# A change to a kernel

A Trainium2 kernel in raw Bass. Each change is traced through the code before it is run; then its result is given, and at the end why.

## The inputs

From the reference program:

~~~python
kernel_name = 'mk_sandwich_d1_jaxref_r8_9905da'
_drawn_inputs = setup_inputs
def setup_inputs(seed: int=0):
    np.random.seed(seed)
    _w = jnp.asarray
    def _L0_attn_setup():
        import jax, jax.numpy as jnp
        import numpy as np
        B, N, D = (8, 256, 128)
        key = jax.random.key(seed)
        k1, k2, k3, k4 = jax.random.split(key, 4)
        data = jax.random.normal(k1, (B, N, D), dtype=jnp.float32)
        W1 = jax.random.normal(k2, (1, D), dtype=jnp.float32) * 0.02
        b1 = jnp.zeros((D,), dtype=jnp.float32)
        W2 = jax.random.normal(k3, (2 * D, D), dtype=jnp.float32) * 0.02
        return {'data': data, 'W1': W1, 'b1': b1, 'W2': W2}
    _L0_attn_in = _L0_attn_setup()
    def _L0_ffn_setup():
        import jax, jax.numpy as jnp
        import numpy as np
        D_IN, D_HID = (128, 512)
        def _ternary(key, shape):
            return jax.random.randint(key, shape, -1, 2).astype(jnp.float32)
        def _tlin(x, w, s):
            return jnp.einsum('bsi,oi->bso', x, w) * s
        key = jax.random.key(seed)
        ks = jax.random.split(key, 12)
        inv = lambda fan: 1.0 / np.sqrt(fan).astype(np.float32)
        return {'x': jax.random.normal(ks[0], (4, 256, D_IN), dtype=jnp.float32), 'w1_w': _ternary(ks[1], (D_HID, D_IN)), 'w1_s': jax.random.uniform(ks[2], (D_HID,), dtype=jnp.float32) * inv(D_IN), 'w2_w': _ternary(ks[3], (D_HID, D_IN)), 'w2_s': jax.random.uniform(ks[4], (D_HID,), dtype=jnp.float32) * inv(D_IN), 'h1_w': _ternary(ks[5], (D_HID, D_HID)), 'h1_s': jax.random.uniform(ks[6], (D_HID,), dtype=jnp.float32) * inv(D_HID), 'h2_w': _ternary(ks[7], (D_HID, D_HID)), 'h2_s': jax.random.uniform(ks[8], (D_HID,), dtype=jnp.float32) * inv(D_HID), 'w3_w': _ternary(ks[9], (D_IN, D_HID)), 'w3_s': jax.random.uniform(ks[10], (D_IN,), dtype=jnp.float32) * inv(D_HID)}
    _L0_ffn_in = _L0_ffn_setup()
    _d = {'L0_attn_data': _L0_attn_in['data'], 'L0_attn_W1': _L0_attn_in['W1'], 'L0_attn_b1': _L0_attn_in['b1'], 'L0_attn_W2': _L0_attn_in['W2'], 'L0_ffn_w1_w': _L0_ffn_in['w1_w'], 'L0_ffn_w1_s': _L0_ffn_in['w1_s'], 'L0_ffn_w2_w': _L0_ffn_in['w2_w'], 'L0_ffn_w2_s': _L0_ffn_in['w2_s'], 'L0_ffn_h1_w': _L0_ffn_in['h1_w'], 'L0_ffn_h1_s': _L0_ffn_in['h1_s'], 'L0_ffn_h2_w': _L0_ffn_in['h2_w'], 'L0_ffn_h2_s': _L0_ffn_in['h2_s'], 'L0_ffn_w3_w': _L0_ffn_in['w3_w'], 'L0_ffn_w3_s': _L0_ffn_in['w3_s']}
    _x0 = _d['L0_attn_data']
    _d['L0_attn_data'] = jax.random.normal(jax.random.fold_in(jax.random.key(seed), 1), (2, 1024, 128), dtype=_x0.dtype)
    del _x0
    return _d
def setup_inputs(seed=0):
    import zlib
    import numpy as np
    out = dict(_drawn_inputs(seed))
    spreads = {'L0_attn_b1': (0.0, 0.269)}
    factors = {}
    for name, (base, spread) in spreads.items():
        noise = np.random.default_rng([zlib.crc32(name.encode()), seed]).standard_normal(out[name].shape)
        drawn = base * np.exp(spread * noise) if base else spread * noise
        out[name] = jnp.asarray(drawn.astype(out[name].dtype))
    for name, factor in factors.items():
        out[name] = (out[name] * factor).astype(out[name].dtype)
    return out
~~~

## The kernel

This version passes the check below. Parts that the changes do not touch are left out, as marked.

~~~python
from contextlib import ExitStack
import concourse.bass as bass
from concourse import mybir
ALU = mybir.AluOpType
ACT = mybir.ActivationFunctionType
AX = mybir.AxisListType
F32 = mybir.dt.float32
F16 = mybir.dt.float16
I32 = mybir.dt.int32
P = 128
EPS = 1e-5
MIN_SQ = 1e-12
N_SCALE = 256.0
W_SCALE = 64.0
LO_SCALE = 2048.0
GT = 4
GW = GT * P
def build(nc, data, identity, cols, attn_w, up_w, h1_w, h2_w, w3_w, s3_row, out):
    D = data.shape[1]
    HID = w3_w.shape[0]
    assert D == P
    M = HID // P
    G = data.shape[0] // GW
    BG = 2
    B = G // BG
    BT = BG * GT
    BW = BG * GW
    units = []
    for i in range(BT):
        for half in range(2):
# ... lines 31 to 33 left out
    NU = len(units)
    NA = NU - 1
    R = 8
    NS = 2 * HID // 512 + 2 * M + M * D // 512
    x_dram = data.rearrange("(g p t) d -> g p t d", p=P, t=GT)
    out_dram = out.rearrange("(g p t) d -> g p t d", p=P, t=GT)
    with ExitStack() as ctx:
        def sb(name, shape, dt=F32):
            return ctx.enter_context(nc.sbuf_tensor(name, shape, dt))
        def sem(name):
            return ctx.enter_context(nc.semaphore(name))
        x = sb("x", [P, G, GT, D])
        x1 = sb("x1", [P, G, GT, D])
        ident = sb("ident", [P, P])
        ones = sb("ones", [P, P])
# ... lines 49 to 52 left out
        wf = sb("wf", [P, NS * 512])
        w_hi = sb("w_hi", [P, NS * 512], F16)
        w_his = sb("w_his", [P, NS * 512], F16)
        w_lo = sb("w_lo", [P, NS * 512], F16)
# ... lines 57 to 60 left out
        aw = sb("aw", [P, 2 * D])
        aw_hi = sb("aw_hi", [P, 2 * D], F16)
        aw_lo = sb("aw_lo", [P, 2 * D], F16)
# ... lines 64 to 72 left out
        nrm = sb("nrm", [P, G, GT, D])
        neg_mean = sb("neg_mean", [P, 4, G, GT])
        n_hi = sb("n_hi", [P, G * GW], F16)
        n_lo = sb("n_lo", [P, G * GW], F16)
        junk = sb("junk", [P, 2, 1024], F16)
        relu = sb("relu", [P, R, 512])
        rows = sb("rows", [P, B, 2, BT])
        row = sb("row", [P, B, BT])
        acc = sb("acc", [P, B, BW])
        z_abs = sb("z_abs", [P, 2, GW])
        z_pos = sb("z_pos", [P, 2, GW])
        sp = sb("sp", [P, 2, GW])
# ... lines 85 to 98 left out
        ps_row = ctx.enter_context(nc.psum_tensor("ps_row", [P, 2, 512], F32))
        ps_two = ctx.enter_context(nc.psum_tensor("ps_two", [P, 2, 512], F32))
        ps_up = ctx.enter_context(nc.psum_tensor("ps_up", [P, 4, 512], F32))
# ... lines 102 to 104 left out
        ones_set = sem("ones_set")
        sums_zeroed = sem("sums_zeroed")
# ... lines 107 to 114 left out
        n_rows_vec = sem("n_rows_vec")
        n_rows_pool = sem("n_rows_pool")
        nT_ready = sem("nT_ready")
        n_hi_ready = sem("n_hi_ready")
        n_lo_ready = sem("n_lo_ready")
        sim_ready = sem("sim_ready")
        relu_done = sem("relu_done")
        acc_done = sem("acc_done")
        row_ready = sem("row_ready")
        count_ready = sem("count_ready")
        z_read = sem("z_read")
# ... lines 126 to 131 left out
        y_done = sem("y_done")
# ... lines 133 to 136 left out
        aw_hi_ready = sem("aw_hi_ready")
        aw_lo_ready = sem("aw_lo_ready")
        w_hi_ready = sem("w_hi_ready")
        w_his_ready = sem("w_his_ready")
        w_lo_up_ready = sem("w_lo_up_ready")
# ... lines 142 to 162 left out
        off_hid = [2 * HID, 2 * HID + M * HID]
# ... lines 164 to 175 left out
        HU = 2 * BG * M
        def hid_turn(n):
            return n + n // HU * BG
        def down_turn(g):
            return HU * (g // BG + 1) + g
        def turn_read(turn):
            b, k = divmod(turn, HU + BG)
            return (gelu_done, b * HU + k + 1) if k < HU else (down_read, b * BG + k - HU + 1)
        def acc_count(n):
            b, u = divmod(n, NU)
            return b * NA + min(u + 1, NA)
        UH = sum(i < GT for i, _, _, _ in units)
        def attn_bank(g, second):
            return ps_up[:, 2 * second + g] if g < BG else ps_row[:, g % BG]
        block = ctx.enter_context(nc.Block())
        @block.sync
        def _(sync):
            sync.dma_start(x[:, 0], x_dram[0]).then_inc(x_in[0], 16)
            sync.dma_start(x[:, 1], x_dram[1]).then_inc(x_in[1], 16)
            sync.dma_start(ident[:], identity).then_inc(ident_in, 16)
            sync.dma_start(aw[:].rearrange("p (k n) -> p k n", k=2), attn_w).then_inc(aw_in, 16)
            sync.dma_start(wf[:, 0:off_hid[0]], up_w).then_inc(up_in, 16)
            sync.dma_start(x[:, 2], x_dram[2]).then_inc(x_in[2], 16)
            sync.dma_start(x[:, 3], x_dram[3]).then_inc(x_in[3], 16)
            sync.dma_start(col[:], cols).then_inc(cols_in, 16)
            for off, w, s in ((off_hid[0], h1_w, h1_in), (off_hid[1], h2_w, h2_in)):
                sync.dma_start(wf[:, off:off + M * HID].rearrange("p (k n) -> p k n", k=M),
                               w.rearrange("(k p) n -> p k n", p=P)).then_inc(s, 16)
            sync.dma_start(wf[:, off_w3:off_w3 + M * D].rearrange("p (k n) -> p k n", k=M),
                           w3_w.rearrange("(k p) n -> p k n", p=P)).then_inc(w3_in, 16)
            sync.dma_start(s3b[:], s3_row.partition_broadcast(P)).then_inc(s3_in, 16)
            for g in range(G):
                sync.wait_ge(out_ready, g + 1)
                sync.dma_start(out_dram[g], x1[:, g]).then_inc(out_stored, 16)
            sync.wait_ge(out_stored, 16 * G)
        @block.gpsimd
        def _(pool):
            steps = [0]
            def step(ins):
                steps[0] += 1
                ins.then_inc(pool_step, 1)
                return steps[0]
            def row_length(g):
                pool.wait_ge(pow0_ready, g + 1)
                s = step(nc.gpsimd.tensor_tensor(gq[:, g], pow0[:, g, 0:GT], pow0[:, g, GT:2 * GT], ALU.mult))
                pool.wait_ge(pool_step, s)
                nc.gpsimd.tensor_tensor(gq[:, g], gq[:, g], base0[:, g, 0:GT], ALU.mult).then_inc(gq_ready, 1)
# ... lines 223 to 232 left out
            def n_rows(g):
                pool.wait_ge(pow0_ready, g + 1)
                normalise(0, g, x[:, g], nrm[:, g], pow0[:, g, 0:GT], n_rows_pool)
            def norm1(g):
                pool.wait_ge(base_ready[1], g + 1)
                normalise(1, g, y2[:, g % 2], y[:, g % 2], rstd[:, 0, g], norm_ready[1])
            def norm2(g):
                pool.wait_ge(base_ready[2], g + 1)
                pool.wait_ge(nT_ready, g + 1)
                normalise(2, g, x1[:, g], nrm[:, g], rstd[:, 1, g], norm_ready[2])
# ... lines 243 to 245 left out
            def weight_lo(i):
                n, c = slices[i]
                pool.wait_ge(blocks[n][2], 16)
                if i >= 2:
                    pool.wait_ge(w_lo_ready, i - 1)
                nc.gpsimd.tensor_scalar(w64[:, i % 2], wf[:, c:c + 512], W_SCALE, 0.0,
                                        ALU.mult, ALU.add).then_inc(w64_ready, 1)
                pool.wait_ge(w64_ready, i + 1)
                pool.wait_ge(w_hi_ready, n + 1)
                nc.gpsimd.tensor_tensor(w_lo[:, c:c + 512], w64[:, i % 2], w_hi[:, c:c + 512],
                                        ALU.subtract).then_inc(w_lo_ready, 1)
            def softplus_hi(g):
                pool.wait_ge(sp_ready, g + 1)
                nc.gpsimd.tensor_scalar(sp_hi[:, g % 2], sp[:, g % 2], 1.0, 0.0,
                                        ALU.mult, ALU.add).then_inc(sp_hi_ready, 1)
            def up_hi(g):
                for m in range(M):
                    n = M * g + m
                    pool.wait_ge(gate_done, n + 1)
                    nc.gpsimd.tensor_scalar(ho_hi[:, g % BG, m], gate_f[:, n % 2], 1.0 / LO_SCALE, 0.0,
                                            ALU.mult, ALU.add).then_inc(up_hi_ready, 1)
            nc.gpsimd.memset(ones[:], 1.0).then_inc(ones_set, 1)
            nc.gpsimd.memset(rows[:], 0.0).then_inc(sums_zeroed, 1)
            for b in range(B):
                nc.gpsimd.memset(acc[:, b, 0:P], 0.0).then_inc(sums_zeroed, 1)
            pool.wait_ge(pool_step, step(nc.gpsimd.memset(neg_half[:], -0.5)))
            row_length(0)
            row_length(1)
            n_rows(2)
            n_rows(3)
            row_length(2)
            row_length(3)
            for i in range(M):
                weight_lo(i)
            softplus_hi(0)
            softplus_hi(1)
            norm1(0)
            norm1(1)
            norm2(0)
            norm2(1)
            up_hi(0)
            weight_lo(M)
            weight_lo(M + 1)
            up_hi(1)
            for i in range(M + 2, len(slices)):
                weight_lo(i)
            softplus_hi(2)
            softplus_hi(3)
            norm1(2)
            norm1(3)
            norm2(2)
            norm2(3)
            norm3(0)
# ... lines 299 to 304 left out
        def _(act):
            steps = [0]
            def step(ins):
                steps[0] += 1
                ins.then_inc(act_step, 1)
                return steps[0]
            def root(g):
                act.wait_ge(base_ready[0], g + 1)
                nc.scalar.activation(root0[:, g], base0[:, g], ACT.Sqrt).then_inc(root_ready, 1)
            def squares(i):
                c, w, made = parts[i]
                if i == 0:
                    act.wait_ge(w_lo_up_ready, 1)
                else:
                    act.wait_ge(w_lo_ready, made)
                if i >= 2:
                    act.wait_ge(lo_sq_ready, i - 1)
                nc.scalar.activation(junk[:, i % 2, 0:w], w_lo[:, c:c + w], ACT.Square,
                                     accum_out=lo_sq[:, i:i + 1]).then_inc(lo_sq_ready, 1)
            def n_high(g):
                act.wait_ge(nT_ready, g + 1)
                nc.scalar.copy(n_hi[:, g * GW:(g + 1) * GW], ps_row[:, g % 2]).then_inc(n_hi_ready, 1)
            def relu_sums(b, us):
                for u in us:
                    i, half, _, w = units[u]
                    n = b * NU + u
                    act.wait_ge(sim_ready, n + 1)
                    if n >= R:
                        act.wait_ge(acc_done, acc_count(n - R))
                        act.wait_ge(relu_done, n - R + 1)
                    elif n == 0:
                        act.wait_ge(sums_zeroed, 1)
                    nc.scalar.activation(relu[:, n % R, 0:w], ps_two[:, n % 2, 0:w], ACT.Relu,
                                         accum_out=rows[:, b, half, i:i + 1]).then_inc(relu_done, 1)
            def softplus(g):
                act.wait_ge(count_ready, g + 1)
                act.wait_ge(colk_ready, 1)
                if g >= 2:
                    act.wait_ge(sp_ready, g - 1)
                w1c, b1c = colk[:, 4 * M:4 * M + 1], col[:, 4 * M + 1:4 * M + 2]
                z = z_abs[:, g % 2]
                s = step(nc.scalar.activation(z, ps_row[:, g % 2], ACT.Abs, bias=b1c, scale=w1c))
                nc.scalar.activation(z_pos[:, g % 2], ps_row[:, g % 2], ACT.Relu, bias=b1c,
                                     scale=w1c).then_inc(z_read, 1)
                act.wait_ge(act_step, s)
                s = step(nc.scalar.activation(z, z, ACT.Exp, scale=-1.0))
                act.wait_ge(act_step, s)
                nc.scalar.activation(z, z, ACT.Ln, bias=1.0).then_inc(softplus_log, 1)
            def a_high(g):
                act.wait_ge(aT_ready, g + 1)
                nc.scalar.copy(a_hi[:, g], ps_row[:, g % 2]).then_inc(a_hi_ready, 1)
            def silu(g):
                for m in range(M):
                    n = M * g + m
                    act.wait_ge(up_ready, 2 * n + 1)
                    if n >= 2:
                        act.wait_ge(gate_done, n - 1)
                    nc.scalar.activation(silu_f[:, n % 2], ps_up[:, 2 * (m % 2)], ACT.Silu,
                                         scale=colk[:, m:m + 1]).then_inc(silu_done, 1)
            def gelu(layer, g):
                dst = (he_hi, ho_hi)[layer]
                scale = colk[:, (2 + layer) * M:(3 + layer) * M]
                for m in range(M):
                    n = hid_index(layer, g, m)
                    src = ps_two[:, hid_turn(n) % 2]
                    act.wait_ge(hid_ready, n + 1)
                    nc.scalar.activation(dst[:, g % BG, m], src, ACT.Gelu,
                                         scale=scale[:, m:m + 1]).then_inc(hid_hi_ready, 1)
                    if n >= 4:
                        act.wait_ge(hid_lo_ready, n - 3)
                    nc.scalar.activation(gelu_f[:, n % 4], src, ACT.Gelu,
                                         scale=scale[:, m:m + 1]).then_inc(gelu_done, 1)
            root(0)
            root(1)
            root(2)
            root(3)
            nc.scalar.preload_act_table_set("natural_log_exp_and_others")
            act.wait_ge(aw_in, 16)
            nc.scalar.activation(aw_hi[:], aw[:], ACT.Copy, scale=W_SCALE).then_inc(aw_hi_ready, 1)
            n_high(0)
            n_high(1)
            squares(0)
            relu_sums(0, range(0, UH))
            softplus(0)
            relu_sums(0, range(UH, NU))
            softplus(1)
            n_high(2)
            n_high(3)
            relu_sums(1, range(NU))
            a_high(0)
            a_high(1)
            silu(0)
            for i in range(1, covers[1]):
                squares(i)
            silu(1)
            gelu(0, 0)
            nc.scalar.preload_act_table_set("natural_log_exp_and_others")
            softplus(2)
            softplus(3)
            gelu(0, 1)
            for i in range(covers[1], covers[2]):
                squares(i)
# ... lines 407 to 415 left out
        @block.tensor
        def _(pe):
            def n_transpose(g):
                if g < 2:
                    pe.wait_ge(n_rows_vec, g + 1)
                    pe.wait_ge(ident_in, 16)
                else:
                    pe.wait_ge(n_rows_pool, g - 1)
                    pe.wait_ge(z_read, g - 1)
                for t in range(GT):
                    mm = nc.tensor.transpose(ps_row[:, g % 2, t * P:(t + 1) * P], nrm[:, g, t], ident[:])
                mm.then_inc(nT_ready, 1)
            def similarity(b, us):
                pe.wait_ge(n_lo_ready, BG * (b + 1))
                for u in us:
                    i, _, first, w = units[u]
                    n = b * NU + u
                    if n >= 2:
                        pe.wait_ge(relu_done, n - 1)
                    r = b * BW + i * P
                    c = b * BW + first
                    dst = ps_two[:, n % 2, 0:w]
                    nc.tensor.matmul(dst, n_hi[:, r:r + P], n_hi[:, c:c + w], start=True, stop=False)
                    nc.tensor.matmul(dst, n_hi[:, r:r + P], n_lo[:, c:c + w], start=False, stop=False)
                    nc.tensor.matmul(dst, n_lo[:, r:r + P], n_hi[:, c:c + w], start=False,
                                     stop=True).then_inc(sim_ready, 1)
            def counter(g):
                b, i = divmod(g, BG)
                pe.wait_ge(acc_done, b * NA + (UH, NA)[i])
                pe.wait_ge(row_ready, g + 1)
                if g == 0:
                    pe.wait_ge(ones_set, 1)
                    pe.wait_ge(sums_zeroed, 3)
                if g >= 2:
                    pe.wait_ge(y_done, g + 1)
                dst = ps_row[:, g % 2]
                nc.tensor.matmul(dst, ones[:], acc[:, b, i * GW:(i + 1) * GW], start=True, stop=False)
                for t in range(GT):
                    j = i * GT + t
                    mm = nc.tensor.matmul(dst[:, t * P:(t + 1) * P], row[:, b, j:j + 1].to_broadcast([P, P]),
                                          ident[:], start=False, stop=(t == GT - 1))
                mm.then_inc(count_ready, 1)
            def row_product(dst, hi, lo, w):
                for t in range(GT):
                    o = dst[:, t * P:(t + 1) * P]
                    c = slice(t * P, (t + 1) * P)
                    nc.tensor.matmul(o, hi[:, c], aw_hi[:, w], start=True, stop=False)
                    nc.tensor.matmul(o, hi[:, c], aw_lo[:, w], start=False, stop=False)
                    mm = nc.tensor.matmul(o, lo[:, c], aw_hi[:, w], start=False, stop=True)
                return mm
            def attn_data(g):
                if g == 0:
                    pe.wait_ge(aw_lo_ready, 1)
                if g < BG:
                    pe.wait_ge(n_lo_ready, g + 1)
                else:
                    pe.wait_ge(a_lo_ready, g - 1)
                c = slice(g * GW, (g + 1) * GW)
                row_product(attn_bank(g, 0), n_hi[:, c], n_lo[:, c], slice(0, D)).then_inc(pa_ready, 1)
            def attn_counter(g):
                pe.wait_ge(sp_hi_ready, g + 1)
                pe.wait_ge(sp_lo_ready, g + 1)
                if g >= BG:
                    pe.wait_ge(z_read, g + 1)
                row_product(attn_bank(g, 1), sp_hi[:, g % 2], sp_lo[:, g % 2],
                            slice(D, 2 * D)).then_inc(pb_ready, 1)
            def a_transpose(g):
                pe.wait_ge(norm_ready[2], g + 1)
                if g < BG:
                    pe.wait_ge(n_lo_ready, g + 3)
                else:
                    pe.wait_ge(y2_done, g + 1)
                for t in range(GT):
                    mm = nc.tensor.transpose(ps_row[:, g % 2, t * P:(t + 1) * P], nrm[:, g, t], ident[:])
                mm.then_inc(aT_ready, 1)
            def product(dst, w_col, hi, lo, first, last, general):
                w = slice(w_col, w_col + P)
                nc.tensor.matmul(dst, w_hi[:, w], hi, start=first, stop=False)
# ... lines 494 to 496 left out
            def up(g, general):
                pe.wait_ge(a_hi_ready, g + 1)
                pe.wait_ge(a_lo_ready, g + 1)
                for m in range(M):
                    n = M * g + m
                    if n == 0:
                        pe.wait_ge(y_done, BG)
                    elif n == 1:
                        pe.wait_ge(y2_done, BG)
                    else:
                        pe.wait_ge(gate_done, n - 1)
                    for j in range(2):
                        product(ps_up[:, 2 * (m % 2) + j], off_up + j * HID + m * P, a_hi[:, g], a_lo[:, g],
                                True, True, general).then_inc(up_ready, 1)
            def hidden(layer, g, general):
                src_hi, src_lo = ((ho_hi, ho_lo), (he_hi, he_lo))[layer]
                for m in range(M):
                    n = hid_index(layer, g, m)
                    turn = hid_turn(n)
                    if turn >= 2:
                        pe.wait_ge(*turn_read(turn - 2))
                    else:
                        pe.wait_ge(relu_done, B * NU)
                    for k in range(M):
                        if m == 0 and layer == 0:
                            pe.wait_ge(up_hi_ready, M * g + k + 1)
                            pe.wait_ge(up_lo_ready, M * g + k + 1)
                        elif m == 0:
                            pe.wait_ge(hid_hi_ready, hid_index(0, g, k) + 1)
                            pe.wait_ge(hid_lo_ready, hid_index(0, g, k) + 1)
                        mm = product(ps_two[:, turn % 2], off_hid[layer] + k * HID + m * P, src_hi[:, g % BG, k],
                                     src_lo[:, g % BG, k], k == 0, k == M - 1, general)
                    mm.then_inc(hid_ready, 1)
            def down(g, general):
                turn = down_turn(g)
                pe.wait_ge(*turn_read(turn - 2))
                pe.wait_ge(hid_hi_ready, hid_index(1, g, M - 1) + 1)
                pe.wait_ge(hid_lo_ready, hid_index(1, g, M - 1) + 1)
                for t in range(GT):
                    o = ps_two[:, turn % 2, t * P:(t + 1) * P]
                    c = slice(t * P, (t + 1) * P)
                    for k in range(M):
                        w = slice(off_w3 + k * D, off_w3 + (k + 1) * D)
                        hi, lo = ho_hi[:, g % BG, k, c], ho_lo[:, g % BG, k, c]
                        nc.tensor.matmul(o, hi, w_hi[:, w], start=(k == 0), stop=False)
                        if general:
                            nc.tensor.matmul(o, hi, w_lo[:, w], start=False, stop=False)
                        mm = nc.tensor.matmul(o, lo, w_his[:, w], start=False, stop=(k == M - 1))
                mm.then_inc(down_ready, 1)
            def flag_value(j):
# ... lines 547 to 552 left out
                nc.tensor.matmul(bank[0:1, 0, 0:2], lo_any[:, j:j + 1], ones[:, 0:2], start=True,
                                 stop=True).then_inc(lo_all_ready, 1)
                pe.wait_ge(flag_ready, j + 1)
                return pe.value_load(flag[0:1, j:j + 1].bitcast(I32), min_val=0, max_val=2**31 - 1)
            def first_up(general):
                up(0, general)
                up(1, general)
            def first_hidden(general):
                hidden(0, 0, general)
                attn_data(2)
                attn_data(3)
                counter(2)
                counter(3)
                hidden(0, 1, general)
            def rest(general):
                attn_counter(2)
                attn_counter(3)
                hidden(1, 0, general)
                a_transpose(2)
                hidden(1, 1, general)
                a_transpose(3)
                down(0, general)
                up(2, general)
                down(1, general)
                up(3, general)
                for layer in (0, 1):
                    for g in (2, 3):
                        hidden(layer, g, general)
                down(2, general)
                down(3, general)
            n_transpose(0)
            n_transpose(1)
            attn_data(0)
            attn_data(1)
            similarity(0, range(0, UH))
            counter(0)
            similarity(0, range(UH, NU))
            counter(1)
            n_transpose(2)
            n_transpose(3)
            attn_counter(0)
            attn_counter(1)
            similarity(1, range(NU))
            a_transpose(0)
            a_transpose(1)
            for j, stages in enumerate((first_up, first_hidden, rest)):
# ... lines 599 to 603 left out
        def _(dve):
            steps = [0]
            def step(ins):
                steps[0] += 1
                ins.then_inc(vec_step, 1)
                return steps[0]
# ... lines 610 to 620 left out
            def ln0(g):
                dve.wait_ge(x_in[g], 16)
                moments(0, g, x[:, g])
                var = mv[:, 0, g, :, 1]
                k = 1.0 / (N_SCALE * N_SCALE)
                step(nc.vector.tensor_scalar(small[:, g], var, EPS, MIN_SQ * k, ALU.add, ALU.mult))
                s = step(nc.vector.tensor_scalar(base0[:, g, GT:2 * GT], var, EPS, None, ALU.add))
                dve.wait_ge(vec_step, s)
                nc.vector.scalar_tensor_tensor(out=base0[:, g, 0:GT], in0=var, scalar=D * k, in1=small[:, g],
                                               op0=ALU.mult, op1=ALU.max).then_inc(base_ready[0], 1)
            def inverse_root(g):
                dve.wait_ge(root_ready, g + 1)
                nc.vector.reciprocal(pow0[:, g], root0[:, g]).then_inc(pow0_ready, 1)
            def n_rows(g):
                dve.wait_ge(pow0_ready, g + 1)
                for t in range(GT):
                    ins = nc.vector.tensor_scalar(nrm[:, g, t], x[:, g, t], mv[:, 0, g, t, 0:1],
                                                  pow0[:, g, t:t + 1], ALU.subtract, ALU.mult)
                ins.then_inc(n_rows_vec, 1)
            def n_low(g):
                dve.wait_ge(n_hi_ready, g + 1)
                c = slice(g * GW, (g + 1) * GW)
                nc.vector.tensor_tensor(n_lo[:, c], ps_row[:, g % 2], n_hi[:, c], ALU.subtract).then_inc(n_lo_ready, 1)
            def column_sums(b, us):
                for u in us:
                    i, half, first, w = units[u]
                    n = b * NU + u
                    skip = P if half == 0 else 0
                    if w == skip:
                        continue
                    dve.wait_ge(relu_done, n + 1)
                    src = relu[:, n % R, skip:w]
                    dst = acc[:, b, first + skip:first + w]
                    if i == 0:
                        ins = nc.vector.tensor_copy(dst, src)
                    else:
                        dve.wait_ge(acc_done, b * NA + u - half)
                        ins = nc.vector.tensor_tensor(dst, dst, src, ALU.add)
                    ins.then_inc(acc_done, 1)
            def row_sums(g):
                b, i = divmod(g, BG)
                dve.wait_ge(relu_done, b * NU + (UH, NU)[i])
                c = slice(i * GT, (i + 1) * GT)
                nc.vector.tensor_tensor(row[:, b, c], rows[:, b, 0, c], rows[:, b, 1, c],
                                        ALU.add).then_inc(row_ready, 1)
            def softplus_sum(g):
                dve.wait_ge(softplus_log, g + 1)
                dve.wait_ge(z_read, g + 1)
                if g >= 2:
                    dve.wait_ge(sp_lo_ready, g - 1)
                nc.vector.tensor_tensor(sp[:, g % 2], z_abs[:, g % 2], z_pos[:, g % 2], ALU.add).then_inc(sp_ready, 1)
            def softplus_low(g):
                dve.wait_ge(sp_hi_ready, g + 1)
                nc.vector.tensor_tensor(sp_lo[:, g % 2], sp[:, g % 2], sp_hi[:, g % 2],
                                        ALU.subtract).then_inc(sp_lo_ready, 1)
            def scale_data(g):
                dve.wait_ge(pa_ready, g + 1)
                dve.wait_ge(gq_ready, g + 1)
                nc.vector.tensor_tensor(y[:, g % 2], attn_bank(g, 0).rearrange("p (t d) -> p t d", t=GT),
                                        gq[:, g].unsqueeze(2).to_broadcast([P, GT, D]), ALU.mult).then_inc(y_done, 1)
            def attn_out(g):
                dve.wait_ge(pb_ready, g + 1)
                dve.wait_ge(y_done, g + 1)
                nc.vector.tensor_tensor(y2[:, g % 2], attn_bank(g, 1).rearrange("p (t d) -> p t d", t=GT),
                                        y[:, g % 2], ALU.add).then_inc(y2_done, 1)
                dve.wait_ge(y2_done, g + 1)
                moments_plus(1, g, y2[:, g % 2], EPS * W_SCALE * W_SCALE)
            def residual(g):
                dve.wait_ge(norm_ready[1], g + 1)
                s = step(nc.vector.tensor_tensor(x1[:, g], x[:, g], y[:, g % 2], ALU.add))
                dve.wait_ge(vec_step, s)
                moments_plus(2, g, x1[:, g], EPS)
# ... lines 693 to 695 left out
            def a_low(g):
                dve.wait_ge(a_hi_ready, g + 1)
                scaled_low(a_lo[:, g], ps_row[:, g % 2], a_hi[:, g], 2 * G * M + g).then_inc(a_lo_ready, 1)
# ... lines 699 to 720 left out
            def hid_low(layer, g):
                src, dst = ((he_hi, he_lo), (ho_hi, ho_lo))[layer]
                for m in range(M):
                    n = hid_index(layer, g, m)
                    dve.wait_ge(gelu_done, n + 1)
                    scaled_low(dst[:, g % BG, m], gelu_f[:, n % 4], src[:, g % BG, m], n).then_inc(hid_lo_ready, 1)
            def ffn_out(g):
                dve.wait_ge(down_ready, g + 1)
                if g == 0:
                    dve.wait_ge(s3_in, 16)
                nc.vector.tensor_tensor(y[:, g % 2], ps_two[:, down_turn(g) % 2].rearrange("p (t d) -> p t d", t=GT),
                                        s3b[:].unsqueeze(1).to_broadcast([P, GT, D]),
                                        ALU.mult).then_inc(down_read, 1)
                dve.wait_ge(down_read, g + 1)
                moments_plus(3, g, y[:, g % 2], EPS * W_SCALE * W_SCALE)
# ... lines 736 to 738 left out
            def weights(n):
                c0, c1, loaded = blocks[n]
                dve.wait_ge(loaded, 16)
                nc.vector.tensor_scalar(w_hi[:, c0:c1], wf[:, c0:c1], W_SCALE, None, ALU.mult).then_inc(w_hi_ready, 1)
                dve.wait_ge(w_hi_ready, n + 1)
                nc.vector.tensor_scalar(w_his[:, c0:c1], w_hi[:, c0:c1], 1.0 / LO_SCALE, None,
                                        ALU.mult).then_inc(w_his_ready, 1)
            def flag_sum(j):
                dve.wait_ge(lo_sq_ready, covers[j])
                nc.vector.tensor_reduce(lo_any[:, j:j + 1], lo_sq[:, 0:covers[j]], AX.X, ALU.add).then_inc(lo_any_ready, 1)
            def flag_out(j):
                dve.wait_ge(lo_all_ready, j + 1)
                bank = (ps_two, ps_two, ps_up)[j]
                nc.vector.tensor_copy(flag[:, j:j + 1], bank[0:1, 0, 0:1]).then_inc(flag_ready, 1)
            ln0(0)
            ln0(1)
            inverse_root(0)
            n_rows(0)
            inverse_root(1)
            n_rows(1)
            ln0(2)
            ln0(3)
            inverse_root(2)
            inverse_root(3)
            n_low(0)
            n_low(1)
            dve.wait_ge(aw_hi_ready, 1)
            nc.vector.scalar_tensor_tensor(out=aw_lo[:], in0=aw[:], scalar=W_SCALE, in1=aw_hi[:], op0=ALU.mult,
                                           op1=ALU.subtract).then_inc(aw_lo_ready, 1)
            weights(0)
            nc.vector.scalar_tensor_tensor(out=w_lo[:, 0:off_hid[0]], in0=wf[:, 0:off_hid[0]], scalar=W_SCALE,
                                           in1=w_hi[:, 0:off_hid[0]], op0=ALU.mult,
                                           op1=ALU.subtract).then_inc(w_lo_up_ready, 1)
            dve.wait_ge(cols_in, 16)
            step(nc.vector.tensor_scalar(colk[:, 0:M], col[:, 0:M], 1.0 / W_SCALE, None, ALU.mult))
            step(nc.vector.tensor_scalar(colk[:, M:2 * M], col[:, M:2 * M], LO_SCALE / W_SCALE, None, ALU.mult))
            step(nc.vector.tensor_scalar(colk[:, 2 * M:4 * M], col[:, 2 * M:4 * M], 1.0 / W_SCALE, None, ALU.mult))
            nc.vector.tensor_scalar(colk[:, 4 * M:4 * M + 1], col[:, 4 * M:4 * M + 1],
                                    1.0 / (N_SCALE * N_SCALE), None, ALU.mult).then_inc(colk_ready, 1)
            column_sums(0, range(0, UH))
            row_sums(0)
            weights(1)
            column_sums(0, range(UH, NU))
            row_sums(1)
            scale_data(0)
            scale_data(1)
            softplus_sum(0)
            softplus_low(0)
            softplus_sum(1)
            softplus_low(1)
            attn_out(0)
            attn_out(1)
            n_low(2)
            n_low(3)
            residual(0)
            residual(1)
            column_sums(1, range(0, 4))
            flag_sum(0)
            flag_out(0)
            a_low(0)
            a_low(1)
            up_gate(0)
            weights(2)
            weights(3)
            column_sums(1, range(4, NU))
            row_sums(2)
            row_sums(3)
            up_gate(1)
            flag_sum(1)
            flag_out(1)
            scale_data(2)
            scale_data(3)
            hid_low(0, 0)
            softplus_sum(2)
            softplus_low(2)
            softplus_sum(3)
            softplus_low(3)
            hid_low(0, 1)
            flag_sum(2)
            flag_out(2)
            attn_out(2)
            attn_out(3)
            hid_low(1, 0)
            residual(2)
            residual(3)
            hid_low(1, 1)
            a_low(2)
            a_low(3)
            ffn_out(0)
            up_gate(2)
            result(0)
            ffn_out(1)
            up_gate(3)
            result(1)
# ... lines 833 to 839 left out
def kernel(**inputs):
# ... lines 841 to 859 left out
    dram = [nc.dram_tensor(n, a.shape, mybir.dt.from_np(a.dtype), kind="ExternalInput").ap()
            for n, a in arrays.items()]
    out = nc.dram_tensor("out", tokens.shape, F32, kind="ExternalOutput").ap()
# ... lines 863 to 866 left out
~~~

## The check

Each version is built for the chip and then run in the instruction-level simulator with its race detector on. The run must end, and the outputs must be finite and agree with the reference within bounds. A version can fail by a data race, a semaphore race, a deadlock, NaN or inf, wrong values, a read of memory that it has not written, or a refusal by the build. The simulator fills memory that was never written with NaN and refuses most reads of bytes that still belong to an earlier tile.

## Change 1, to the kernel above

~~~diff
--- before.py
+++ after.py
@@ -78,7 +78,7 @@
         relu = sb("relu", [P, R, 512])
         rows = sb("rows", [P, B, 2, BT])
         row = sb("row", [P, B, BT])
-        acc = sb("acc", [P, B, BW])
+        acc = sb("acc", [P, BW])
         z_abs = sb("z_abs", [P, 2, GW])
         z_pos = sb("z_pos", [P, 2, GW])
         sp = sb("sp", [P, 2, GW])
@@ -119,6 +119,7 @@
         n_lo_ready = sem("n_lo_ready")
         sim_ready = sem("sim_ready")
         relu_done = sem("relu_done")
+        strip_added = sem("strip_added")
         acc_done = sem("acc_done")
         row_ready = sem("row_ready")
         count_ready = sem("count_ready")
@@ -181,12 +182,11 @@
         def turn_read(turn):
             b, k = divmod(turn, HU + BG)
             return (gelu_done, b * HU + k + 1) if k < HU else (down_read, b * BG + k - HU + 1)
-        def acc_count(n):
-            b, u = divmod(n, NU)
-            return b * NA + min(u + 1, NA)
         UH = sum(i < GT for i, _, _, _ in units)
         def attn_bank(g, second):
             return ps_up[:, 2 * second + g] if g < BG else ps_row[:, g % BG]
+        def n_bank(g):
+            return ps_row[:, g] if g < BG else ps_up[:, g]
         block = ctx.enter_context(nc.Block())
         @block.sync
         def _(sync):
@@ -266,33 +266,33 @@
                                             ALU.mult, ALU.add).then_inc(up_hi_ready, 1)
             nc.gpsimd.memset(ones[:], 1.0).then_inc(ones_set, 1)
             nc.gpsimd.memset(rows[:], 0.0).then_inc(sums_zeroed, 1)
-            for b in range(B):
-                nc.gpsimd.memset(acc[:, b, 0:P], 0.0).then_inc(sums_zeroed, 1)
+            nc.gpsimd.memset(acc[:, 0:P], 0.0).then_inc(sums_zeroed, 1)
             pool.wait_ge(pool_step, step(nc.gpsimd.memset(neg_half[:], -0.5)))
+            n_rows(1)
             row_length(0)
-            row_length(1)
             n_rows(2)
             n_rows(3)
+            row_length(1)
             row_length(2)
             row_length(3)
+            softplus_hi(0)
+            softplus_hi(1)
             for i in range(M):
                 weight_lo(i)
-            softplus_hi(0)
-            softplus_hi(1)
             norm1(0)
             norm1(1)
+            softplus_hi(2)
             norm2(0)
+            softplus_hi(3)
             norm2(1)
             up_hi(0)
             weight_lo(M)
             weight_lo(M + 1)
             up_hi(1)
+            norm1(2)
+            norm1(3)
             for i in range(M + 2, len(slices)):
                 weight_lo(i)
-            softplus_hi(2)
-            softplus_hi(3)
-            norm1(2)
-            norm1(3)
             norm2(2)
             norm2(3)
             norm3(0)
@@ -323,15 +323,18 @@
                                      accum_out=lo_sq[:, i:i + 1]).then_inc(lo_sq_ready, 1)
             def n_high(g):
                 act.wait_ge(nT_ready, g + 1)
-                nc.scalar.copy(n_hi[:, g * GW:(g + 1) * GW], ps_row[:, g % 2]).then_inc(n_hi_ready, 1)
+                nc.scalar.copy(n_hi[:, g * GW:(g + 1) * GW], n_bank(g)).then_inc(n_hi_ready, 1)
             def relu_sums(b, us):
                 for u in us:
                     i, half, _, w = units[u]
                     n = b * NU + u
                     act.wait_ge(sim_ready, n + 1)
                     if n >= R:
-                        act.wait_ge(acc_done, acc_count(n - R))
                         act.wait_ge(relu_done, n - R + 1)
+                        if n < NU + R:
+                            act.wait_ge(acc_done, min(n - R + 1, NA))
+                        else:
+                            act.wait_ge(strip_added, n - NU - R + 1)
                     elif n == 0:
                         act.wait_ge(sums_zeroed, 1)
                     nc.scalar.activation(relu[:, n % R, 0:w], ps_two[:, n % 2, 0:w], ACT.Relu,
@@ -376,21 +379,24 @@
                                          scale=scale[:, m:m + 1]).then_inc(gelu_done, 1)
             root(0)
             root(1)
+            n_high(0)
             root(2)
+            n_high(1)
             root(3)
             nc.scalar.preload_act_table_set("natural_log_exp_and_others")
             act.wait_ge(aw_in, 16)
             nc.scalar.activation(aw_hi[:], aw[:], ACT.Copy, scale=W_SCALE).then_inc(aw_hi_ready, 1)
-            n_high(0)
-            n_high(1)
-            squares(0)
-            relu_sums(0, range(0, UH))
-            softplus(0)
-            relu_sums(0, range(UH, NU))
-            softplus(1)
+            relu_sums(0, range(0, 4))
             n_high(2)
             n_high(3)
+            relu_sums(0, range(4, UH + 2))
+            softplus(0)
+            relu_sums(0, range(UH + 2, NU))
+            softplus(1)
+            squares(0)
             relu_sums(1, range(NU))
+            softplus(2)
+            softplus(3)
             a_high(0)
             a_high(1)
             silu(0)
@@ -398,9 +404,6 @@
                 squares(i)
             silu(1)
             gelu(0, 0)
-            nc.scalar.preload_act_table_set("natural_log_exp_and_others")
-            softplus(2)
-            softplus(3)
             gelu(0, 1)
             for i in range(covers[1], covers[2]):
                 squares(i)
@@ -416,14 +419,13 @@
         @block.tensor
         def _(pe):
             def n_transpose(g):
-                if g < 2:
-                    pe.wait_ge(n_rows_vec, g + 1)
+                if g == 0:
                     pe.wait_ge(ident_in, 16)
+                    pe.wait_ge(n_rows_vec, 1)
                 else:
-                    pe.wait_ge(n_rows_pool, g - 1)
-                    pe.wait_ge(z_read, g - 1)
+                    pe.wait_ge(n_rows_pool, g)
                 for t in range(GT):
-                    mm = nc.tensor.transpose(ps_row[:, g % 2, t * P:(t + 1) * P], nrm[:, g, t], ident[:])
+                    mm = nc.tensor.transpose(n_bank(g)[:, t * P:(t + 1) * P], nrm[:, g, t], ident[:])
                 mm.then_inc(nT_ready, 1)
             def similarity(b, us):
                 pe.wait_ge(n_lo_ready, BG * (b + 1))
@@ -439,17 +441,31 @@
                     nc.tensor.matmul(dst, n_hi[:, r:r + P], n_lo[:, c:c + w], start=False, stop=False)
                     nc.tensor.matmul(dst, n_lo[:, r:r + P], n_hi[:, c:c + w], start=False,
                                      stop=True).then_inc(sim_ready, 1)
+            def strip_sums(us):
+                for u in us:
+                    i, half, first, w = units[u]
+                    n = NU + u
+                    skip = P if half == 0 else 0
+                    pe.wait_ge(relu_done, n + 1)
+                    if u == 0:
+                        pe.wait_ge(z_read, BG)
+                    c0, c1 = first + skip, first + w
+                    for h in range(BG):
+                        a, b = max(c0, h * GW), min(c1, (h + 1) * GW)
+                        if a < b:
+                            mm = nc.tensor.matmul(ps_row[:, h, a - h * GW:b - h * GW], ones[:],
+                                                  relu[:, n % R, a - first:b - first], start=(i == 0), stop=False)
+                    mm.then_inc(strip_added, 1)
             def counter(g):
                 b, i = divmod(g, BG)
-                pe.wait_ge(acc_done, b * NA + (UH, NA)[i])
+                dst = ps_row[:, g % 2]
+                if b == 0:
+                    if g == 0:
+                        pe.wait_ge(ones_set, 1)
+                        pe.wait_ge(sums_zeroed, 2)
+                    pe.wait_ge(acc_done, (UH, NA)[i])
+                    nc.tensor.matmul(dst, ones[:], acc[:, i * GW:(i + 1) * GW], start=True, stop=False)
                 pe.wait_ge(row_ready, g + 1)
-                if g == 0:
-                    pe.wait_ge(ones_set, 1)
-                    pe.wait_ge(sums_zeroed, 3)
-                if g >= 2:
-                    pe.wait_ge(y_done, g + 1)
-                dst = ps_row[:, g % 2]
-                nc.tensor.matmul(dst, ones[:], acc[:, b, i * GW:(i + 1) * GW], start=True, stop=False)
                 for t in range(GT):
                     j = i * GT + t
                     mm = nc.tensor.matmul(dst[:, t * P:(t + 1) * P], row[:, b, j:j + 1].to_broadcast([P, P]),
@@ -466,23 +482,24 @@
             def attn_data(g):
                 if g == 0:
                     pe.wait_ge(aw_lo_ready, 1)
-                if g < BG:
-                    pe.wait_ge(n_lo_ready, g + 1)
-                else:
+                pe.wait_ge(n_lo_ready, g + 1)
+                if g >= BG:
                     pe.wait_ge(a_lo_ready, g - 1)
                 c = slice(g * GW, (g + 1) * GW)
                 row_product(attn_bank(g, 0), n_hi[:, c], n_lo[:, c], slice(0, D)).then_inc(pa_ready, 1)
             def attn_counter(g):
                 pe.wait_ge(sp_hi_ready, g + 1)
                 pe.wait_ge(sp_lo_ready, g + 1)
-                if g >= BG:
-                    pe.wait_ge(z_read, g + 1)
+                if g < BG:
+                    pe.wait_ge(n_lo_ready, g + 3)
+                else:
+                    pe.wait_ge(y_done, g + 1)
                 row_product(attn_bank(g, 1), sp_hi[:, g % 2], sp_lo[:, g % 2],
                             slice(D, 2 * D)).then_inc(pb_ready, 1)
             def a_transpose(g):
                 pe.wait_ge(norm_ready[2], g + 1)
                 if g < BG:
-                    pe.wait_ge(n_lo_ready, g + 3)
+                    pe.wait_ge(z_read, g + 3)
                 else:
                     pe.wait_ge(y2_done, g + 1)
                 for t in range(GT):
@@ -558,21 +575,19 @@
                 up(0, general)
                 up(1, general)
             def first_hidden(general):
+                attn_data(2)
                 hidden(0, 0, general)
-                attn_data(2)
+                attn_counter(2)
                 attn_data(3)
-                counter(2)
-                counter(3)
                 hidden(0, 1, general)
             def rest(general):
-                attn_counter(2)
                 attn_counter(3)
                 hidden(1, 0, general)
+                hidden(1, 1, general)
                 a_transpose(2)
-                hidden(1, 1, general)
-                a_transpose(3)
                 down(0, general)
                 up(2, general)
+                a_transpose(3)
                 down(1, general)
                 up(3, general)
                 for layer in (0, 1):
@@ -582,17 +597,26 @@
                 down(3, general)
             n_transpose(0)
             n_transpose(1)
+            similarity(0, range(0, 4))
+            n_transpose(2)
+            n_transpose(3)
+            similarity(0, range(4, UH + 2))
+            counter(0)
+            similarity(0, range(UH + 2, NU))
             attn_data(0)
             attn_data(1)
-            similarity(0, range(0, UH))
-            counter(0)
-            similarity(0, range(UH, NU))
             counter(1)
-            n_transpose(2)
-            n_transpose(3)
-            attn_counter(0)
-            attn_counter(1)
-            similarity(1, range(NU))
+            similarity(1, range(0, 3))
+            for u in range(3, NU):
+                similarity(1, [u])
+                strip_sums([u - 3])
+                if u == 5:
+                    attn_counter(0)
+                if u == 8:
+                    attn_counter(1)
+            strip_sums(range(NU - 3, NA))
+            counter(2)
+            counter(3)
             a_transpose(0)
             a_transpose(1)
             for j, stages in enumerate((first_up, first_hidden, rest)):
@@ -640,21 +664,20 @@
             def n_low(g):
                 dve.wait_ge(n_hi_ready, g + 1)
                 c = slice(g * GW, (g + 1) * GW)
-                nc.vector.tensor_tensor(n_lo[:, c], ps_row[:, g % 2], n_hi[:, c], ALU.subtract).then_inc(n_lo_ready, 1)
-            def column_sums(b, us):
+                nc.vector.tensor_tensor(n_lo[:, c], n_bank(g), n_hi[:, c], ALU.subtract).then_inc(n_lo_ready, 1)
+            def column_sums(us):
                 for u in us:
                     i, half, first, w = units[u]
-                    n = b * NU + u
                     skip = P if half == 0 else 0
                     if w == skip:
                         continue
-                    dve.wait_ge(relu_done, n + 1)
-                    src = relu[:, n % R, skip:w]
-                    dst = acc[:, b, first + skip:first + w]
+                    dve.wait_ge(relu_done, u + 1)
+                    src = relu[:, u % R, skip:w]
+                    dst = acc[:, first + skip:first + w]
                     if i == 0:
                         ins = nc.vector.tensor_copy(dst, src)
                     else:
-                        dve.wait_ge(acc_done, b * NA + u - half)
+                        dve.wait_ge(acc_done, u - half)
                         ins = nc.vector.tensor_tensor(dst, dst, src, ALU.add)
                     ins.then_inc(acc_done, 1)
             def row_sums(g):
@@ -755,77 +778,76 @@
             inverse_root(0)
             n_rows(0)
             inverse_root(1)
-            n_rows(1)
             ln0(2)
+            n_low(0)
+            inverse_root(2)
+            n_low(1)
             ln0(3)
-            inverse_root(2)
             inverse_root(3)
-            n_low(0)
-            n_low(1)
-            dve.wait_ge(aw_hi_ready, 1)
-            nc.vector.scalar_tensor_tensor(out=aw_lo[:], in0=aw[:], scalar=W_SCALE, in1=aw_hi[:], op0=ALU.mult,
-                                           op1=ALU.subtract).then_inc(aw_lo_ready, 1)
-            weights(0)
-            nc.vector.scalar_tensor_tensor(out=w_lo[:, 0:off_hid[0]], in0=wf[:, 0:off_hid[0]], scalar=W_SCALE,
-                                           in1=w_hi[:, 0:off_hid[0]], op0=ALU.mult,
-                                           op1=ALU.subtract).then_inc(w_lo_up_ready, 1)
             dve.wait_ge(cols_in, 16)
             step(nc.vector.tensor_scalar(colk[:, 0:M], col[:, 0:M], 1.0 / W_SCALE, None, ALU.mult))
             step(nc.vector.tensor_scalar(colk[:, M:2 * M], col[:, M:2 * M], LO_SCALE / W_SCALE, None, ALU.mult))
             step(nc.vector.tensor_scalar(colk[:, 2 * M:4 * M], col[:, 2 * M:4 * M], 1.0 / W_SCALE, None, ALU.mult))
             nc.vector.tensor_scalar(colk[:, 4 * M:4 * M + 1], col[:, 4 * M:4 * M + 1],
                                     1.0 / (N_SCALE * N_SCALE), None, ALU.mult).then_inc(colk_ready, 1)
-            column_sums(0, range(0, UH))
+            column_sums(range(0, 2))
+            dve.wait_ge(aw_hi_ready, 1)
+            nc.vector.scalar_tensor_tensor(out=aw_lo[:], in0=aw[:], scalar=W_SCALE, in1=aw_hi[:], op0=ALU.mult,
+                                           op1=ALU.subtract).then_inc(aw_lo_ready, 1)
+            weights(0)
+            column_sums(range(2, 6))
+            n_low(2)
+            n_low(3)
+            column_sums(range(6, UH))
             row_sums(0)
+            column_sums(range(UH, NU))
+            row_sums(1)
+            nc.vector.scalar_tensor_tensor(out=w_lo[:, 0:off_hid[0]], in0=wf[:, 0:off_hid[0]], scalar=W_SCALE,
+                                           in1=w_hi[:, 0:off_hid[0]], op0=ALU.mult,
+                                           op1=ALU.subtract).then_inc(w_lo_up_ready, 1)
+            softplus_sum(0)
             weights(1)
-            column_sums(0, range(UH, NU))
-            row_sums(1)
             scale_data(0)
+            softplus_sum(1)
+            softplus_low(0)
             scale_data(1)
-            softplus_sum(0)
-            softplus_low(0)
-            softplus_sum(1)
             softplus_low(1)
             attn_out(0)
             attn_out(1)
-            n_low(2)
-            n_low(3)
             residual(0)
+            row_sums(2)
+            row_sums(3)
             residual(1)
-            column_sums(1, range(0, 4))
             flag_sum(0)
-            flag_out(0)
+            softplus_sum(2)
+            softplus_low(2)
+            softplus_sum(3)
             a_low(0)
             a_low(1)
+            flag_out(0)
             up_gate(0)
+            softplus_low(3)
             weights(2)
-            weights(3)
-            column_sums(1, range(4, NU))
-            row_sums(2)
-            row_sums(3)
             up_gate(1)
             flag_sum(1)
             flag_out(1)
             scale_data(2)
+            weights(3)
+            attn_out(2)
+            hid_low(0, 0)
             scale_data(3)
-            hid_low(0, 0)
-            softplus_sum(2)
-            softplus_low(2)
-            softplus_sum(3)
-            softplus_low(3)
+            attn_out(3)
+            residual(2)
             hid_low(0, 1)
+            residual(3)
             flag_sum(2)
             flag_out(2)
-            attn_out(2)
-            attn_out(3)
             hid_low(1, 0)
-            residual(2)
-            residual(3)
             hid_low(1, 1)
             a_low(2)
-            a_low(3)
             ffn_out(0)
             up_gate(2)
+            a_low(3)
             result(0)
             ffn_out(1)
             up_gate(3)
~~~

### Trace

1. The diff, in order.
- `acc` loses its batch axis. Semaphore `strip_added` is new, `acc_count` goes, and `n_bank(g)` gives `ps_row[:, g]` for g<2 and `ps_up[:, g]` for g=2,3.
- Pool: one `acc` memset, `n_rows(1)` moved here, `softplus_hi` earlier, and `norm1(2)`, `norm1(3)` ahead of the later `weight_lo` calls.
- ACT: `relu_sums` slot waits change, and `softplus(2)`, `softplus(3)` come right after `relu_sums(1, ...)`.
- PE: `strip_sums` accumulates batch 1 in `ps_row`. `counter`, `attn_data`, `attn_counter` and `a_transpose` waits change. `attn_counter(2)` goes into `first_hidden`, while `attn_counter(3)` stays in `rest`.
- DVE: `column_sums` serves batch 0 only, and the whole call order is rearranged.

2. Start-up order. Does `n_high(0)` between the roots block? DVE runs ln0(0), ln0(1), inverse_root(0), n_rows(0), inverse_root(1), ln0(2), n_low(0). `n_transpose(0)` needs `n_rows_vec` 1, which n_rows(0) gives. `root(2)` needs `base_ready[0]` 3, which ln0(2) gives before n_low(0). `n_transpose(1)` waits `n_rows_pool` 1, from Pool's first `n_rows(1)`, which needs `pow0_ready` 2. `root(3)` needs ln0(3), issued after n_low(1), whose `n_high(1)` precedes root(3) on ACT. No cycle. `normalise` and `moments` are left out.

3. Units. BT=8, and with pieces of at most 512 columns rows 0..3 give two units and rows 4..7 one, so NU=12. `NA = NU - 1` = 11 fits a single skipped unit (row 7, width 128), and UH=8. The unit-building lines are left out, but these constants agree.

4. `relu` slots, R=8. n=8 waits `acc_done` 1. n=12 waits 5, so unit 4 of slot 4 has been added. n=19 waits min(12, 11)=11, and unit 11 is never added. n=20 waits `strip_added` 1, which is n=12 in slot 4. n=23 waits 4, which is n=15 in slot 7. Each count names the right last reader.

5. `strip_sums` in PSUM. u=0: c0=128, c1=512, bank 0, `start=True`. u=1: bank 1, all 512 columns, `start=True`. u=2: first=128, columns 256..640, split into bank 0 256..512 and bank 1 0..128, `start=False`. Is bank 0, columns 0..128, ever started? The Trainium skill's page on PSUM says that a first matmul clears the bits over the whole 2 KiB bank, and that a later one overwrites where the bit is clear. `counter(2)` at t=0 therefore overwrites there, and t=1..3 add. The strips cover u-3 = 0..8 and then `range(NU - 3, NA)` = 9, 10, eleven in all. Operands are fp32 from SBUF, as the former `acc` matmul's were.

6. Who holds `ps_row` then? Strip 0 waits `z_read` 2, so both batch-0 softplus reads have ended. `attn_data(0)` and `attn_data(1)` use `ps_up` 0 and 1. `attn_counter(0)` uses `ps_up[2]` after `n_lo_ready` 3, so n_low(2) has read it. `a_transpose(0)` waits `z_read` 3. `attn_data(2)` waits `a_lo_ready` 1, and `attn_counter(2)` waits `y_done` 3. These overwrites are ordered.

7. `sp`, `sp_hi` reuse. softplus_hi(2) overwrites `sp_hi[:, 0]`, which attn_counter(0) reads. It waits `sp_ready` 3, from softplus_sum(2), which DVE issues after attn_out(0) waited `pb_ready` 1. Ordered. For softplus_sum(2), `sp_lo_ready` 1 covers `sp`; `z_abs` is covered by `sp_ready` 1 in `softplus(2)`.

8. Middle of the run. `counter(2)` needs `row_ready` 3: row_sums(2) waits `relu_done` 20 and stands after residual(0). residual(0) needs norm1(0), hence attn_out(0), hence attn_counter(0), issued at u=5. That needs only sp_hi and sp_lo of g=0. softplus_sum(2) needs counter(2), with nothing later of DVE's in its path. Pool's softplus_hi(2) before norm2(0) is met by softplus_sum(2), which follows residual(1) and flag_sum(0). Progress reaches `first_up`.

9. Stage `first_hidden`. PE: attn_data(2), hidden(0, 0), attn_counter(2), attn_data(3), hidden(0, 1). DVE: scale_data(2), weights(3), attn_out(2), hid_low(0, 0), scale_data(3), attn_out(3). Can attn_out(2) block hidden(0, 0)? The first four gelus have n<4 and skip `hid_lo_ready`, so hidden(0, 0) finishes; attn_counter(2) then raises `pb_ready` to 3 and attn_out(2) passes. scale_data(3) has `pa_ready` 4 from attn_data(3). Both pass.

10. Now attn_out(3). It begins `dve.wait_ge(pb_ready, g + 1)`, here 4. The fourth increment is from `attn_counter(3)`, whose only call is the first line of `rest`. `rest` is stage j=2 of `for j, stages in enumerate((first_up, first_hidden, rest))`. The five lines of the loop body are left out, but `flag_value(j)` ends with `pe.wait_ge(flag_ready, j + 1)` and returns the value that selects `general`, and `rest` takes that argument. With j=2 PE needs `flag_ready` 3, which `flag_out(2)` gives.

11. Where is flag_out(2) on DVE? The new order is `attn_out(3)`, `residual(2)`, `hid_low(0, 1)`, `residual(3)`, `flag_sum(2)`, `flag_out(2)`. So DVE is held at `pb_ready` 4 before flag_out(2), and PE is held at `flag_ready` 3 before attn_counter(3). The old order put flag_sum(2) and flag_out(2) before attn_out(2) and attn_out(3), which broke this cycle.

12. A second path shows the same. Pool's norm1(3) waits `base_ready[1]` 4, which follows attn_out(3), and the remaining `weight_lo` calls come after norm1(3). ACT's last `squares` need those, and flag_sum(2) waits `lo_sq_ready` at covers[2]. All four engines come to rest.

13. Other places. y[:, 0] is rewritten by ffn_out(0) after residual(2), and y2[:, 0] by attn_out(2) after residual(0) waited norm1(0). No earlier fault shows in the printed lines.

14. Weighing. The cycle of steps 10 and 11 holds on every schedule, since each engine's wait is program order against a fixed count. It depends only on flag 2 being fetched before `rest`, which the argument of `rest` requires. The forecast is a deadlock: DVE in attn_out(3), PE in flag_value(2).

Verdict before the run: it deadlocks (chance of passing: 4 in 100).

### Result

The version deadlocked.

~~~text
DeadlockException: Deadlock detected!
simulate(): machine quiescent with 11 timeline(s) still parked — deadlock:
  Core 0: PE waits for DVE, DVE waits for PE.
  The program has branches, so an instruction said to be still to come may never run.
  Core 0: PE is stuck at I-1321 (EventSemaphore, just before kernel.py:570): lo_any_ready (Sem158) is 2 and must be >= 3. DVE I-2876 (TensorReduce, kernel.py:771) would add 1, but comes 39 instructions after I-2816, where DVE is stuck.
  Core 0: DVE is stuck at I-2816 (EventSemaphore, just before kernel.py:707): pb_ready (Sem144) is 3 and must be >= 4. PE I-1349 (Matmult, kernel.py:480) would add 1, but comes 18 instructions after I-1321, where PE is stuck; 1 more instruction would add to it.
  Core 0: SP is stuck at I-65 (DMACopy, kernel.py:209): out_ready (Sem173) is 0 and must be >= 1. DVE I-2946 (TensorTensor, kernel.py:761) would add 1, but comes 88 instructions after I-2816, where DVE is stuck; 3 more instructions would add to it.
  Core 0: ACT is stuck at I-510 (EventSemaphore, just bef
~~~

## Trying a fix

Steps 10 and 11 found it: PE, short of `lo_any_ready` 3, precedes `attn_counter(3)`, while DVE, short of `pb_ready` 4, precedes `flag_sum(2)`. The same slip likely recurs at `a_transpose(3)`/`up(2)`: unchanged ACT lines suited the old order, so those tail calls return, `a_transpose(2)` as a precaution.

~~~diff
--- before.py
+++ after.py
@@ -581,12 +581,12 @@
                 attn_data(3)
                 hidden(0, 1, general)
+                attn_counter(3)
             def rest(general):
-                attn_counter(3)
                 hidden(1, 0, general)
+                a_transpose(2)
                 hidden(1, 1, general)
-                a_transpose(2)
+                a_transpose(3)
                 down(0, general)
                 up(2, general)
-                a_transpose(3)
                 down(1, general)
                 up(3, general)
@@ -846,7 +846,7 @@
             hid_low(1, 1)
             a_low(2)
+            a_low(3)
             ffn_out(0)
             up_gate(2)
-            a_low(3)
             result(0)
             ffn_out(1)
~~~

`attn_counter(3)` now precedes flag 2; `hidden(0, 1)` needs only `hid_low(0, 0)`, and `y_done` 4 comes from `scale_data(3)`, before `attn_out(3)`. In the tail, old DVE order makes `a_high(3)` likely precede `silu(2)`; `up(2)` at n=10 needs `gate_done` 9, so `a_transpose(3)` must come first. The restored order passed before. Left-out ACT, Pool and flag lines, and races after flag 2, remain the risk; a pass is likely. Chance of passing: 84 in 100.

The patched version passed the check.

The run confirms that the patched version ends without the deadlock; it was not run on a chip. Moving `attn_counter(3)` cures it. The restored tail calls rest on an inference about left-out ACT and gate lines; no run tested them alone. They give up the change's later `a_transpose(2)`, `a_transpose(3)` and `a_low(3)`. "needs only `hid_low(0, 0)`" is false: `hidden(0, 1)` also waits for `up_hi_ready` and `up_lo_ready`.

## Why change 1 failed

The deciding rule is in the code: a wait placed before an engine's own later increment cannot be met by another engine that first needs that increment. A chip would hang too (not run): the Trainium skill's page on debugging hangs names an unsatisfiable set of semaphore waits as a cause. The kernel above was protected because DVE called `flag_sum(2)` and `flag_out(2)` before `attn_out(2)`.

The trace in hindsight. The forecast was right, and steps 10 and 11 decided it. One detail is false in step 11: "PE is held at `flag_ready` 3". PE stops earlier in the same `flag_value`, at `lo_any_ready`; that wait is among the left-out lines. The cycle is the same. Step 8's "needs only sp_hi and sp_lo of g=0" leaves out `attn_counter(0)`'s wait for `n_lo_ready` 3; `similarity(1, ...)` has already waited for 4 there, so nothing changes. Step 10's "The five lines of the loop body" counts too many: the decorator of `def _(dve):` must be among the five lines left out there. The cycle does not depend on it. Steps 3 and 5 rest on left-out unit lines, step 9 on the left-out `hid_index`, and step 12 on left-out `moments_plus`, `normalise` and slice lists. The message confirms step 9's point that DVE passes `attn_out(2)`, and step 12's that ACT parks. The trace did not follow the reordered calls after the third flag. The patched version restores their earlier order, so its pass does not show whether the change's order there would also have deadlocked.

To carry over. When calls are reordered on engines that wait for each other, list every wait that an engine meets before an increment that another engine needs, and check that none of them needs, directly or through a third engine, an increment that is issued only after the wait for that first one. The fetch of a value for a branch is such a wait.
